# A change to a kernel

A Trainium2 kernel in raw Bass. Each change is traced through the code before it is run; then its result is given, and at the end why.

## The inputs

From the reference program:

~~~python
kernel_name = 'mk_sandwich_d1_jaxref_r4_3cd17d'
~~~

The reference program's inputs, by name, type and shape:

~~~text
L0_attn_x: float32 [4, 2048, 256]
L0_attn_qkv_w: float32 [768, 256]
L0_attn_proj_w: float32 [256, 256]
L0_attn_proj_b: float32 [256]
L0_attn_curvature: float32 [1, 4, 1, 1]
L0_ffn_ln_gamma: float32 [256]
L0_ffn_ln_beta: float32 [256]
L0_ffn_mu: float32 [256, 16, 16]
L0_ffn_scale: float32 [1]
L0_ffn_w1: float32 [16, 256, 64]
L0_ffn_b1: float32 [16, 64]
L0_ffn_w2: float32 [16, 64, 256]
L0_ffn_b2: float32 [16, 256]
~~~

## The kernel

This version passes the check below. Parts that the changes do not touch are left out, as marked.

~~~python
from contextlib import ExitStack
import concourse.bass as bass
from concourse import mybir
F32 = mybir.dt.float32
BF16 = mybir.dt.bfloat16
ALU = mybir.AluOpType
ACT = mybir.ActivationFunctionType
AX_X = mybir.AxisListType.X
B, T, C = 4, 2048, 256
P = 128
NT = T // P
H, HD = 16, 16
G = 4
NG = H // G
N_STD, N_COS, N_HYP = 6, 6, 4
E, S, HID = 16, 16, 64
SLOTS = E * S
KROWS = 6 * HD + 6
PW = HD + 1
HW3 = 3 * PW
QT = 512
NQT = T // QT
JB = QT // P
BIG = 1e30
LN_EPS = 1e-5
ARG_MIN = 1.0 + 1.1920929e-07
COS_G, MIX_G, STD_G, HYP_G = 2, 1, 0, 3
MAX_HEADS = {STD_G: 4, MIX_G: 2, COS_G: 0, HYP_G: 4}
UNITS = [(qt, kb) for qt in range(NQT) for kb in range(JB * (qt + 1))]
NU = len(UNITS)
PLAIN = [(g, qt, kb) for g in (COS_G, MIX_G, STD_G) for qt, kb in UNITS]
NP = len(PLAIN)
BSLOT = 2 * NP
NSLOT = B * BSLOT
NK = B * NU
HYP_FIRST, HYP_LAST = 6, NSLOT - 2
PERIOD = ("log", "root", "values", "dist", "logdist", "inverse")
PACE = 2
LOADING = {HYP_G: 40, MIX_G: 40, STD_G: 74}
STEPS, TIGHT = (0, 2, 3, 5, 6, 8, 9), (0, 1, 2, 2, 3, 4, 5)
SIDE_US, EARLY_US, EARLY = 2.1, 3.0, 6
TAKE_US, ADD_US, CHUNK_US, MISC_US = 0.68, 1.1, 0.6, 0.69
def stack_rows():
    rows, row = [], 0
    for n in (3, 2, 1):
        rows += [("k", HD * row, 0, HD * n), ("k", 6 * HD + row, 3 * HD, n)]
        rows += [("q", HD * to, HD * (3 - n), HD) for to in range(row, row + n)]
        rows.append(("q", 6 * HD + row, 3 * HD + 3 - n, n))
        row += n
    return rows
STACK_ROWS = stack_rows()
STACK_DMAS = len(STACK_ROWS)
def chain_steps(b, qt):
# ... lines 54 to 59 stand in the diff
    at, where = {}, {}
    for m, (what, n) in enumerate(order):
        s = HYP_FIRST + m * (HYP_LAST - HYP_FIRST) // (len(order) - 1)
        if (what, n) == ("values", NK - 1):
            s += 1
        if n >= 0:
            at.setdefault(s, []).append((what, n))
# ... lines 67 to 73 stand in the diff
        for h in range(G):
            s = where["log", n] - 4 + h // 2
            flow[s].append(("take", n, h))
            load[s] += TAKE_US
        load[where["root", n] + 1] += ADD_US
    for b in range(B):
        for qt in range(NQT):
            n = b * NU + UNITS.index((qt, 0))
            s = where["inverse", n - 1] + 3 if n else where["inverse", 0] - 1
            assert s + 1 <= where["inverse", n] + 1
            for h in range(G):
                flow[s + h // 2].append(("spread", b, qt, h))
                load[s + h // 2] += MISC_US
            chain[b, qt] = s - chain_steps(b, qt)[-1]
    ends = []
    for b in range(B):
        for g in range(NG):
            for qt in range(NQT):
                kb = JB * (qt + 1) - 1
# ... lines 93 to 99 stand in the diff
        assert tile < 2 or ends[tile - 2][0] + 1 < s
        flow[s + 1].append(("untranspose", tile))
        load[s + 1] += 2 * MISC_US
    tiles = []
    for b in range(B):
        for qt in range(NQT):
            for g in (HYP_G, STD_G, MIX_G):
                due = chain[b, qt] if g == HYP_G else plain_slot(b, g, qt, 0) - 3
                free = {HYP_G: (b - 1) * BSLOT + 2 * NP * 2 // 3, MIX_G: b * BSLOT, STD_G: b * BSLOT}[g]
                some = [("chunk", b, g, qt, j, c, h) for j in range(JB) for c in range(qt + 1)
                        for h in range(MAX_HEADS[g])]
                if g != HYP_G:
                    some += [("split", b, g, qt)] + [("rows", b, g, qt, hp) for hp in range(MAX_HEADS[g] // 2)]
                tiles.append((due, g, 0 if b == 0 else free + LOADING[g], some))
    s, left = 0, EARLY_US
    while tiles:
        ready = [t for t in tiles if t[2] <= s]
        if not ready:
            s += 1
            left = SIDE_US - load[s]
            continue
        tile = min(ready, key=lambda t: t[:2])
        tiles.remove(tile)
        for task in tile[3]:
            while left <= 0:
                s += 1
                left += (EARLY_US if s < EARLY else SIDE_US) - load[s]
            assert s <= tile[0], (task, s, tile[0])
            flow[s].append(task)
            left -= 2.0 if task[0] == "split" else CHUNK_US
    return flow, chain, ends
U = 4
FAC = 12
BANKED = ("chunk", "rows", "spread", "untranspose", "take")
def build_constants(nc, ctx, d):
# ... lines 135 to 138 left out
    k["identb"] = sb("identb", [P, P], BF16)
# ... lines 140 to 142 left out
    k["neg_lowb"] = sb("neg_lowb", [P, P], BF16)
# ... lines 144 to 149 left out
    k["root"] = sb("root", [P, N_HYP])
    return k
def block_constants(nc, ctx, k, d):
# ... lines 153 to 155 left out
    with nc.Block() as block:
        @block.sync
        def _(sp):
            sp.dma_start(k["curv"][:, :], d["curv"].partition_broadcast(P)).then_inc(curv_loaded, 16)
        @block.gpsimd
        def _(pool):
# ... lines 162 to 171 left out
            made(g.affine_select(out=k["ident"][:, :], in_=k["zero"][:, :], pattern=[[-1, P]],
                                 compare_op=ALU.not_equal, fill=1.0, base=0, channel_multiplier=1))
            made(g.affine_select(out=k["neg_up"][:, :], in_=k["zero"][:, :], pattern=[[1, P]],
                                 compare_op=ALU.is_ge, fill=-BIG, base=0, channel_multiplier=-1))
            made(g.affine_select(out=k["neg_upb"][:, :], in_=k["zero"][:, :], pattern=[[1, P]],
                                 compare_op=ALU.is_ge, fill=-BIG, base=0, channel_multiplier=-1))
            made(g.affine_select(out=k["pos_upb"][:, :], in_=k["zero"][:, :], pattern=[[1, P]],
                                 compare_op=ALU.is_ge, fill=BIG, base=0, channel_multiplier=-1))
            made(g.affine_select(out=k["neg_lowb"][:, :], in_=k["zero"][:, :], pattern=[[-1, P]],
                                 compare_op=ALU.is_ge, fill=-BIG, base=0, channel_multiplier=1))
            made(g.tensor_copy(k["identb"][:, :], k["ident"][:, :]))
        @block.vector
        def _(dve):
# ... lines 185 to 187 left out
        def _(act):
            act.wait_ge(inv_made, 1)
            nc.scalar.activation(k["root"][:, :], k["inv_c"][:, :], ACT.Sqrt)
def block_project(nc, k, d):
    ctx = ExitStack()
    with ctx:
# ... lines 194 to 197 left out
        def sem(name):
            return ctx.enter_context(nc.semaphore("a_" + name))
# ... lines 200 to 224 left out
        halves = [ps(f"half{u}") for u in range(4)]
# ... lines 226 to 230 left out
        w_loaded, x_loaded = sem("w_loaded"), sem("x_loaded")
        filled = sem("filled")
        x_free, bs_done, var_ready, std_ready, rstd_ready = map(
            sem, ["x_free", "bs_done", "var_ready", "std_ready", "rstd_ready"])
        xn_ready, xt_psum, xt_ready, qkv_done, rot_done, qk_ready, v_ready = map(
            sem, ["xn_ready", "xt_psum", "xt_ready", "qkv_done", "rot_done", "qk_ready", "v_ready"])
        roots_ready, fac_step = map(sem, ["roots_ready", "fac_step"])
        sc_done, hi_done, r_done, mid_done, lo_done, aug_done, tp_done, evq_done, evk_done = map(
            sem, ["sc_done", "hi_done", "r_done", "mid_done", "lo_done", "aug_done", "tp_done", "evq_done",
                  "evk_done"])
        v_stored, parts_stored = sem("v_stored"), sem("parts_stored")
        NW = 3
        with nc.Block() as block:
            @block.sync
            def _(sp):
# ... lines 246 to 264 left out
                with sp.Fori(0, B - 1) as b:
                    sequence(b, True)
                sequence(B - 1, False)
                sp.wait_ge(v_stored, 16 * B + 16)
                sp.wait_ge(parts_stored, 32 * B + 32)
            @block.gpsimd
            def _(pool):
# ... lines 272 to 284 left out
                with pool.Fori(0, B) as b:
                    with pool.Fori(0, NT // U) as m:
                        for u in range(U):
# ... lines 288 to 294 left out
                            g.tensor_tensor(qk[:, :, 1, :], t1[:, :, 1, :], t2[:, :, 0, :],
                                            ALU.subtract).then_inc(qk_ready, 1)
# ... lines 297 to 309 left out
            def _(dve):
# ... lines 311 to 315 left out
                with dve.Fori(0, B) as b:
# ... lines 317 to 362 left out
                    step(v.tensor_tensor(rest, aug, AP3[:, :, :, 0], ALU.subtract))
# ... lines 364 to 366 left out
                    step(v.tensor_tensor(AP3[:, :, :, 2], rest, AP3[:, :, :, 1], ALU.subtract))
                    assert steps[0] == FAC
                    with dve.Fori(0, NT // U) as m:
# ... lines 370 to 381 left out
                        for u in range(U):
# ... lines 383 to 385 left out
                            v.tensor_tensor(R[:, u, :, :], QKS[:, u, :, :], stv[u][:, :, 0, 0:HD],
                                            ALU.subtract).then_inc(r_done, 1)
                        for u in range(U):
                            i = b * NT + m * U + u
                            dve.wait_ge(mid_done, i + 1 + U)
                            v.tensor_tensor(stv[u][:, :, 2, 0:HD], R[:, u, :, :], stv[u][:, :, 1, 0:HD],
                                            ALU.subtract).then_inc(lo_done, 1)
# ... lines 393 to 399 left out
            def _(act):
# ... lines 401 to 410 left out
                with act.Fori(0, B) as b:
# ... lines 412 to 460 left out
            def _(pe):
# ... lines 462 to 468 left out
                with pe.Fori(0, B) as b:
# ... lines 470 to 492 left out
                    with pe.Fori(0, NT // U) as m:
                        pe.wait_ge(xt_ready, b * NT + NT + U)
                        pe.wait_ge(rot_done, b * NT + NT + U)
                        for u in range(U):
                            i = b * NT + m * U + u
                            pe.wait_ge(lo_done, i + 1 + U)
                            pe.wait_ge(hi_done, i + 1 + U)
                            pe.wait_ge(mid_done, i + 1 + U)
                            pe.wait_ge(aug_done, i + 1)
                            pe.wait_ge(evq_done, i + 1)
                            pe.wait_ge(evk_done, i + 1)
                            st_ = ST[:, u, :, :].rearrange("p (a x) w -> p a (x w)", x=2)
                            for qk in range(2):
                                bank = (tq_bank, tk_bank)[qk][u]
                                for a in range(H // 2):
                                    ins = t.transpose(bank[0:2 * HW3, a * P:(a + 1) * P], st_[:, 8 * qk + a, :],
                                                      k["identb"][:, :])
                            ins.then_inc(tp_done, 1)
VAR = 5
def layer_norm_stats(nc, dve, stats, st, b, var_ready, std_ready, rstd_ready):
    v = nc.vector
    pick = stats[:, :, :].rearrange("p n s -> p s n")
    v.tensor_tensor(st[:, 0, :], pick[:, 1, :], pick[:, 4, :], ALU.add).then_inc(var_ready, 1)
    v.tensor_tensor(st[:, 1, :], pick[:, 1, :], pick[:, 4, :], ALU.subtract).then_inc(var_ready, 1)
    v.tensor_tensor(st[:, 2, :], pick[:, 2, :], pick[:, 5, :], ALU.add).then_inc(var_ready, 1)
    dve.wait_ge(var_ready, b * VAR + 3)
    v.tensor_tensor(st[:, 4, :], st[:, 1, :], st[:, 1, :], ALU.mult).then_inc(var_ready, 1)
    dve.wait_ge(var_ready, b * VAR + 4)
    v.scalar_tensor_tensor(out=st[:, 3, :], in0=st[:, 4, :], scalar=C / 4.0, in1=st[:, 2, :], op0=ALU.mult,
                           op1=ALU.add).then_inc(var_ready, 1)
    dve.wait_ge(std_ready, b + 1)
    v.reciprocal(st[:, 5, :], st[:, 4, :]).then_inc(rstd_ready, 1)
    dve.wait_ge(rstd_ready, b * 2 + 1)
    v.scalar_tensor_tensor(out=st[:, 0, :], in0=st[:, 0, :], scalar=-0.5, in1=st[:, 5, :], op0=ALU.mult,
                           op1=ALU.mult).then_inc(rstd_ready, 1)
NTILE = B * NG * NQT
MSPLIT = 5
HYP_DVE, HYP_ACT = 5, 5
# ... lines 531 to 537 stand in the diff
    bank_of = {t: n for n, t in enumerate(banked)}
    splits = [t for t in order if t[0] == "split"]
    tile_of = {(b, g, qt): n for n, (_, b, g, qt) in enumerate(ends)}
    diag_hyp = [n for n in range(NK) if UNITS[n % NU][1] >= JB * UNITS[n % NU][0]]
    stack_at, stack_nth, v_at, v_nth = {}, {}, {}, {}
    place = {HYP_G: 0, COS_G: 1, MIX_G: 2, STD_G: 3}
    for b in range(B):
        for g in range(NG):
            stack_at[b, g] = place[g]
            stack_nth[b, g] = sum(x == place[g] for x in stack_at.values())
        place[HYP_G], place[MIX_G], place[STD_G] = place[MIX_G], place[STD_G], place[HYP_G]
        for i, g in enumerate((COS_G, MIX_G, STD_G)):
# ... lines 550 to 555 stand in the diff
            return ctx.enter_context(nc.sbuf_tensor("b_" + name, shape, dt))
        def ps(name, shape, dt=F32):
            return ctx.enter_context(nc.psum_tensor("b_" + name, shape, dt))
        def sem(name):
            return ctx.enter_context(nc.semaphore("b_" + name))
        KS = sb("KS", [P, NG, G, T], BF16)
        QS = sb("QS", [P, NG, G, T], BF16)
        E = sb("E", [P, 2, G, QT])
        EH = sb("EH", [P, 1, G, QT])
        A = sb("A", [P, 3, G, QT])
        M = sb("M", [P, G, QT])
        V = sb("V", [P, 3, NT, G * PW])
        OS = sb("OS", [P, 2, QT])
        YT = sb("YT", [P, 2, JB, G * HD])
        RZ = sb("RZ", [P, 2, JB * G])
        mxp = sb("mxp", [P, JB * G, NQT])
        mrow = sb("mrow", [P, JB * G])
        mres = sb("mres", [P, JB * G])
        mparts = sb("mparts", [P, 2, JB * G, 3], BF16)
        mhyp = sb("mhyp", [P, NT, G])
        hw = sb("hw", [P, 2, NT, G])
        score = [ps(f"score{i}", [P, 2, QT]) for i in range(2)]
        obank = [ps(f"out{i}", [P, QT]) for i in range(2)]
        sbank = [ps(f"side{i}", [P, QT]) for i in range(2)]
        stack_loaded = [sem(f"stack_loaded{s}") for s in range(NG)]
        v_loaded = [sem(f"v_loaded{i}") for i in range(3)]
        y_stored = [sem(f"y_stored{i}") for i in range(2)]
        s_ready, e_ready, x_ready, pv_done, pvh_done, os_ready, side_ready, side_free, banks_filled = map(
            sem, ["s_ready", "e_ready", "x_ready", "pv_done", "pvh_done", "os_ready", "side_ready",
                  "side_free", "banks_filled"])
        storing = sem("storing")
        rz_ready, split_step, least_done, hyp_dve, hyp_act, mask_step = map(
            sem, ["rz_ready", "split_step", "least_done", "hyp_dve", "hyp_act", "mask_step"])
# ... lines 589 to 594 stand in the diff
            return n // NP, *PLAIN[n % NP]
        def first_query(qt, kb):
            return max(0, kb - JB * qt) * P
        def hyp_tile(buf, n, half=None):
            c0 = first_query(*UNITS[n % NU])
            heads = slice(0, G) if half is None else slice(2 * half, 2 * half + 2)
            return buf[:, n % 3 if buf is A else 0, heads, c0:QT]
        with nc.Block() as block:
            @block.sync
            def _(sp):
                def load_stack(b, g, some=range(STACK_DMAS)):
                    at = stack_at[b, g]
                    for i in some:
                        side, to, row, rows = STACK_ROWS[i]
                        part = d["parts_h"][b, "qk".index(side), G * g:G * g + G, :, :]
                        if side == "k" or rows == HD:
                            src = part[:, row:row + rows, :].rearrange("h r t -> r h t")
                        else:
                            src = part[:, row, :].partition_broadcast(rows)
                        sp.dma_start((KS if side == "k" else QS)[to:to + rows, at, :, :], src
                                     ).then_inc(stack_loaded[at], 16)
                def load_v(b, g):
                    sp.dma_start(V[:, v_at[b, g], :, :], d["v_dram"][b, g, :, :, :]).then_inc(v_loaded[v_at[b, g]], 16)
                def wait_products(b, g):
                    if g == HYP_G:
                        sp.wait_ge(pvh_done, (b + 1) * NU + THREE)
                    else:
                        sp.wait_ge(pv_done, plain_slot(b, g, *UNITS[-1]) // 2 + 1 + TWO)
                def wait_scores(b, g):
                    if g == HYP_G:
                        sp.wait_ge(side_free, bank_of["take", (b + 1) * NU - 1, G - 1] + 1 + TWO)
                    else:
                        sp.wait_ge(s_ready, plain_slot(b, g, *UNITS[-1]) + 2)
                def store(tile):
                    _, b, g, qt = ends[tile]
                    sp.wait_ge(side_free, bank_of["untranspose", tile] + 1 + TWO)
                    sp.sem_inc(storing, 1)
                    sp.dma_start(
                        d["y_dram"][b, qt * QT:(qt + 1) * QT, 64 * g:64 * g + 64].rearrange("(j p) c -> p j c", p=P),
# ... lines 634 to 644 left out
                third = 2 * NP // 3
                for s in range(SLOTS_ALL):
                    b, at = s // BSLOT, s % BSLOT
                    for what, n in passes.get(s - 3, []):
                        if what == "values" and n % NU == NU - 1 and n + 1 < NK:
                            wait_products(n // NU, HYP_G)
                            load_v(n // NU + 1, HYP_G)
                    if b < B and at == third + 2:
                        wait_products(b, COS_G)
                        load_v(b, STD_G)
                    if b + 1 < B and at == 2 * third + 2:
                        wait_products(b, MIX_G)
                        load_v(b + 1, COS_G)
                    if 0 < b < B and at == 2:
                        wait_products(b - 1, STD_G)
                        load_v(b, MIX_G)
                    if b + 1 < B:
                        if at == third + 4:
                            wait_scores(b, COS_G)
                        if at == 2 * third + 2:
                            wait_scores(b, MIX_G)
                        paced(at, third + 4, b + 1, COS_G)
                        paced(at, 2 * third + 2, b + 1, HYP_G)
                    if 0 < b < B:
                        if at == 4:
                            wait_scores(b - 1, STD_G)
                            wait_scores(b - 1, HYP_G)
                        paced(at, 4, b, MIX_G)
                        paced(at, 4 + PACE * STACK_DMAS, b, STD_G)
                    for task in flow[s]:
                        if task[0] == "untranspose":
                            store(task[1])
                for i in range(2):
                    sp.wait_ge(y_stored[i], 16 + 16 * (NTILE // 2))
            @block.tensor
            def _(pe):
                t = nc.tensor
                pe.sem_inc(pv_done, TWO)
                pe.sem_inc(pvh_done, THREE)
                pe.wait_ge(banks_filled, 2)
                def scores(s):
                    b, g, qt, kb = plain_unit(s // 2)
                    half, at = s % 2, stack_at[b, g]
                    if (qt, kb, half) == (0, 0, 0):
                        pe.wait_ge(stack_loaded[at], stack_nth[b, g] * 16 * STACK_DMAS)
                    if (kb, half) == (0, 0) and g in (STD_G, MIX_G):
# ... lines 691 to 705 stand in the diff
                    tile = tile_of[b, g, qt]
                    if (qt, kb) == (0, 0):
                        pe.wait_ge(v_loaded[v_at[b, g]], v_nth[b, g] * 16)
                    if kb == 0:
                        before = [m for m, x in enumerate(ends) if (x[2] == HYP_G) == hyp and m < tile]
                        if before:
                            pe.wait_ge(os_ready, before[-1] + 1 + TWO)
                    if hyp:
# ... lines 714 to 719 stand in the diff
                        ins = t.matmul(obank[hyp][32 * h:32 * h + PW, c0:QT],
                                       V[:, v_at[b, g], kb, PW * h:PW * h + PW], probs[:, h, c0:QT],
                                       start=(kb == 0), stop=(kb == JB * (qt + 1) - 1))
                    ins.then_inc(pvh_done if hyp else pv_done, 1)
                def side_task(task):
                    if task[0] == "split":
                        return
                    n = bank_of[task]
                    out = sbank[n % 2]
                    pe.wait_ge(side_free, n - 2 + 1 + TWO)
                    if task[0] == "chunk":
                        _, b, g, qt, j, c, h = task
                        at = stack_at[b, g]
                        if (qt, j, c, h) == (0, 0, 0, 0):
                            pe.wait_ge(stack_loaded[at], stack_nth[b, g] * 16 * STACK_DMAS)
                        diag = c == qt
                        wide = (j + 1) * P if diag else QT
                        q = qt * QT + j * P
                        ins = t.matmul(out[:, 0:wide], QS[0:KROWS, at, h, q:q + P],
                                       KS[0:KROWS, at, h, c * QT:c * QT + wide], start=True, stop=not diag)
                        if diag:
                            mask = k["pos_upb"] if g == HYP_G else k["neg_upb"]
                            ins = t.matmul(out[:, j * P:(j + 1) * P], mask[:, :], k["identb"][:, :],
                                           start=False, stop=True)
                    elif task[0] == "take":
                        _, u, h = task
                        b, qt, kb = hyp_unit(u)
                        at = stack_at[b, HYP_G]
                        c0 = first_query(qt, kb)
                        ins = t.matmul(out[:, c0:QT], KS[0:KROWS, at, h, kb * P:(kb + 1) * P],
                                       QS[0:KROWS, at, h, qt * QT + c0:(qt + 1) * QT], start=True,
                                       stop=True)
                    elif task[0] == "rows":
                        _, b, g, qt, hp = task
                        m = splits.index(("split", b, g, qt))
                        pe.wait_ge(split_step, (m + 1) * MSPLIT)
                        for x in range(2):
                            for j in range(JB):
                                c = (x * JB + j) * P
                                ins = t.transpose(out[:, :].bitcast(BF16)[96:99, c:c + P],
                                                  mparts[:, m % 2, j * G + 2 * hp + x, :], k["identb"][:, :])
                    elif task[0] == "spread":
                        _, b, qt, h = task
                        pe.wait_ge(hyp_act, (b * NQT + qt + 1) * HYP_ACT)
                        for j in range(JB):
                            ins = t.matmul(out[:, j * P:(j + 1) * P],
                                           mhyp[:, qt * JB + j, h:h + 1].to_broadcast([P, P]), k["ident"][:, :],
                                           start=True, stop=True)
                    else:
                        tile = task[1]
                        pe.wait_ge(os_ready, tile + 1 + TWO)
                        for j in range(JB):
                            ins = t.transpose(out[:, j * P:(j + 1) * P], OS[:, tile % 2, j * P:(j + 1) * P],
                                              k["ident"][:, :])
                    ins.then_inc(side_ready, 1)
                scores(0)
                for s in range(SLOTS_ALL):
                    some = (len(flow[s]) + 1) // 2
                    if s + 1 < NSLOT:
# ... lines 779 to 786 stand in the diff
                        if what == "values":
                            values(n, True)
            @block.scalar
            def _(act):
                a = nc.scalar
                act.sem_inc(e_ready, TWO)
                a.preload_act_table_set("natural_log_exp_and_others")
                def largest_scores(b, qt, part):
                    n, m = (b * NQT + qt) * HYP_DVE, (b * NQT + qt) * HYP_ACT
                    j = slice(qt * JB, (qt + 1) * JB)
                    w0, w1 = hw[:, 0, j, :], hw[:, 1, j, :]
                    if part == 1:
                        act.wait_ge(hyp_dve, n + 2)
                        a.activation(w0, w0, ACT.Ln, bias=k["m_one"][:, :]).then_inc(hyp_act, 1)
                        act.wait_ge(hyp_act, m + 1)
                        a.activation(w0, w0, ACT.Exp, scale=0.5).then_inc(hyp_act, 1)
                    elif part == 3:
                        act.wait_ge(hyp_dve, n + 3)
                        a.activation(w1, w1, ACT.Ln).then_inc(hyp_act, 1)
                    elif part == 5:
                        act.wait_ge(hyp_dve, n + 5)
                        a.activation(w1, w1, ACT.Ln).then_inc(hyp_act, 1)
                        act.wait_ge(hyp_act, m + 4)
                        a.activation(mhyp[:, j, :], w1, ACT.Exp, scale=-1.0).then_inc(hyp_act, 1)
                def exp_plain(s):
                    n, half = s // 2, s % 2
                    c0 = first_query(*plain_unit(n)[2:])
                    if half == 0:
                        act.wait_ge(pv_done, n - 2 + 1 + TWO)
                    act.wait_ge(s_ready, s + 1)
                    a.activation(E[:, n % 2, 2 * half:2 * half + 2, c0:QT], score[half][:, :, c0:QT],
                                 ACT.Exp).then_inc(e_ready, 1)
                def log_of_square(n):
                    x = hyp_tile(EH, n)
                    act.wait_ge(sq_done, 2 * n + 2)
                    a.activation(x, x, ACT.Ln, bias=k["m_one"][:, :]).then_inc(ln1_done, 1)
                def root(n):
# ... lines 824 to 831 left out
                def log_of_distance(n):
                    act.wait_ge(ln2_done, n + 1)
                    for h in range(G):
                        x = A[:, n % 3, h, first_query(*UNITS[n % NU]):QT]
                        ins = a.activation(x, x, ACT.Ln, bias=k["eps_dis"][:, :], scale=k["root"][:, h:h + 1])
                    ins.then_inc(ln3_done, 1)
                def inverse(n):
# ... lines 839 to 845 left out
                PASS = {"log": log_of_square, "root": root, "values": hyp_values, "dist": distance,
                        "logdist": log_of_distance, "inverse": inverse}
                for s in range(SLOTS_ALL):
                    if s < NSLOT:
                        exp_plain(s)
                    for what, n in passes.get(s, []):
                        PASS[what](n)
                    for (b, qt), first in chain.items():
                        for part in (1, 3, 5):
                            if s - first == chain_steps(b, qt)[part]:
                                largest_scores(b, qt, part)
            @block.gpsimd
            def _(pool):
                g = nc.gpsimd
                pool.sem_inc(sum_pool, 1)
                def square(n, half):
                    if half == 0:
                        pool.wait_ge(sum_dve, n + 1)
                    else:
                        pool.wait_ge(sum_pool, n + 1)
                    pool.wait_ge(side_free, bank_of["take", n, 2 * half + 1] + 1 + TWO)
                    x = hyp_tile(A, n, half)
                    g.tensor_tensor(hyp_tile(EH, n, half), x, x, ALU.mult).then_inc(sq_done, 1)
                def add_root(n):
                    pool.wait_ge(root_done, n + 1)
                    x = hyp_tile(A, n, 1)
                    g.tensor_tensor(x, x, hyp_tile(EH, n, 1), ALU.add).then_inc(sum_pool, 1)
                def subtract(n, half):
                    b, qt, kb = hyp_unit(n)
                    hh, c0 = slice(2 * half, 2 * half + 2), first_query(qt, kb)
                    if kb == 0:
                        pool.wait_ge(side_free, bank_of["spread", b, qt, G - 1] + 1 + TWO)
                    pool.wait_ge(rec_done, n + 1)
                    x = hyp_tile(A, n, half)
                    ins = g.tensor_tensor(x, x, M[:, hh, c0:QT], ALU.subtract)
                    if kb >= JB * qt:
                        ins.then_inc(mask_step, 1)
                        pool.wait_ge(mask_step, 2 * diag_hyp.index(n) + half + 1)
                        x = A[:, n % 3, hh, c0:c0 + P]
# ... lines 885 to 899 stand in the diff
                dve.sem_inc(os_ready, TWO)
                dve.sem_inc(side_free, TWO)
                dve.sem_inc(sum_dve, 1)
                for bank in obank:
                    v.memset(bank[:, :], 0.0).then_inc(banks_filled, 1)
                def least_a(b, qt, part):
                    n, m = (b * NQT + qt) * HYP_DVE, (b * NQT + qt) * HYP_ACT
                    j = slice(qt * JB, (qt + 1) * JB)
                    w0, w1 = hw[:, 0, j, :], hw[:, 1, j, :]
                    if part == 0:
                        v.tensor_scalar(w1, mhyp[:, j, :], ARG_MIN, None, ALU.max).then_inc(hyp_dve, 1)
                        dve.wait_ge(hyp_dve, n + 1)
                        v.tensor_tensor(w0, w1, w1, ALU.mult).then_inc(hyp_dve, 1)
                    elif part == 2:
                        dve.wait_ge(hyp_act, m + 2)
                        v.tensor_tensor(w1, w1, w0, ALU.add).then_inc(hyp_dve, 1)
                    elif part == 4:
                        dve.wait_ge(hyp_act, m + 3)
                        v.tensor_tensor(w1, w1, k["root"][:, :].unsqueeze(1).to_broadcast([P, JB, G]),
                                        ALU.mult).then_inc(hyp_dve, 1)
                        dve.wait_ge(hyp_dve, n + 4)
                        v.tensor_scalar(w1, w1, 1e-6, None, ALU.add).then_inc(hyp_dve, 1)
                def add_root(n):
                    dve.wait_ge(root_done, n + 1)
                    x = hyp_tile(A, n, 0)
                    v.tensor_tensor(x, x, hyp_tile(EH, n, 0), ALU.add).then_inc(sum_dve, 1)
                def split(b, g, qt, before):
                    m = splits.index(("split", b, g, qt))
                    n = m * MSPLIT
                    nh = MAX_HEADS[g]
                    cols = mxp[:, :, :].rearrange("p (j h) c -> p j h c", h=G)[:, :, 0:nh, 0:qt + 1]
                    row = mrow[:, :].rearrange("p (j h) -> p j h", h=G)[:, :, 0:nh]
                    res = mres[:, :].rearrange("p (j h) -> p j h", h=G)[:, :, 0:nh]
                    part = mparts[:, m % 2, :, :].rearrange("p (j h) a -> p j h a", h=G)[:, :, 0:nh, :]
                    dve.wait_ge(side_free, before + 1 + TWO)
# ... lines 935 to 938 left out
                    v.tensor_tensor(res, row, part[:, :, :, 0], ALU.subtract).then_inc(split_step, 1)
# ... lines 940 to 942 left out
                    v.tensor_tensor(part[:, :, :, 2], res, part[:, :, :, 1], ALU.subtract).then_inc(split_step, 1)
                def side_task(task, before):
# ... lines 945 to 950 left out
                    if task[0] == "chunk":
                        _, b, g, qt, j, c, h = task
                        wide = (j + 1) * P if c == qt else QT
                        v.tensor_reduce(mxp[:, j * G + h, c:c + 1], src[:, 0:wide], AX_X,
                                        ALU.min if g == HYP_G else ALU.max).then_inc(side_free, 1)
                        if g == HYP_G and (j, c, h) == (JB - 1, qt, G - 1):
                            dve.wait_ge(side_free, n + 1 + TWO)
                            v.tensor_reduce(mhyp[:, qt * JB:(qt + 1) * JB, :].rearrange("p j h -> p (j h)"),
                                            mxp[:, :, 0:qt + 1], AX_X, ALU.min).then_inc(least_done, 1)
                            dve.wait_ge(least_done, b * NQT + qt + 1)
                    elif task[0] == "take":
                        _, u, h = task
                        if h == 0:
                            dve.wait_ge(pvh_done, u - 3 + 1 + THREE)
                        c0 = first_query(*UNITS[u % NU])
                        v.tensor_scalar(A[:, u % 3, h, c0:QT], src[:, c0:QT], ARG_MIN, None,
                                        ALU.max).then_inc(side_free, 1)
                    elif task[0] == "rows":
                        _, b, g, qt, hp = task
                        v.tensor_copy(QS[96:99, stack_at[b, g], 2 * hp:2 * hp + 2, qt * QT:(qt + 1) * QT],
                                      src[:, :].bitcast(BF16)[96:99, :].rearrange("p (h t) -> p h t", h=2)
                                      ).then_inc(side_free, 1)
                    elif task[0] == "spread":
                        _, b, qt, h = task
                        if b or qt:
                            dve.wait_ge(sub_done, 2 * (b * NU + UNITS.index((qt, 0))))
                        v.tensor_copy(M[:, h, :], src[:, :]).then_inc(side_free, 1)
                    else:
# ... lines 979 to 983 left out
                        v.tensor_tensor(YT[:, tile % 2, :, :].rearrange("p j (h e) -> p (j h) e", e=HD),
                                        o[:, :, 0:HD], RZ[:, tile % 2, :].unsqueeze(2).to_broadcast(
                                            [P, JB * G, HD]), ALU.mult).then_inc(side_free, 1)
                def evacuate(tile):
                    _, b, g, qt = ends[tile]
                    if g == HYP_G:
                        n = b * NU + UNITS.index((qt, JB * (qt + 1) - 1))
                        dve.wait_ge(pvh_done, n + 1 + THREE)
                    else:
                        n = plain_slot(b, g, qt, JB * (qt + 1) - 1) // 2
                        dve.wait_ge(pv_done, n + 1 + TWO)
                    v.tensor_copy(OS[:, tile % 2, :], obank[g == HYP_G][:, :]).then_inc(os_ready, 1)
                before = -1
                for s in range(SLOTS_ALL):
                    for what, n in passes.get(s - 1, []):
                        if what == "root":
                            add_root(n)
# ... lines 1001 to 1003 left out
                    for task in flow[s]:
                        side_task(task, before)
                        before = bank_of.get(task, before)
# ... lines 1007 to 1010 left out
def block_experts(nc, k, d):
    ctx = ExitStack()
    with ctx:
# ... lines 1014 to 1017 left out
        def sem(name):
            return ctx.enter_context(nc.semaphore("c_" + name))
# ... lines 1020 to 1028 left out
        w1 = sb("w1", [P, 2, E, HID])
        b1T = sb("b1T", [HID, E])
        w2 = sb("w2", [HID, E, C])
# ... lines 1032 to 1063 left out
        (weights, filled, prep, mu_psum, mu_root, x_loaded, y_loaded, out_stored) = map(
            sem, ["weights", "filled", "prep", "mu_psum", "mu_root", "x_loaded", "y_loaded", "out_stored"])
        (yt_psum, yt_ready, ao_psum, ao_ready, bs_done, var_ready, std_ready, rstd_ready) = map(
            sem, ["yt_psum", "yt_ready", "ao_psum", "ao_ready", "bs_done", "var_ready", "std_ready", "rstd_ready"])
        (n_ready, x2_ready, hn_step, hn_root, len_root, xn_a, xn_b, xn_ready) = map(
            sem, ["n_ready", "x2_ready", "hn_step", "hn_root", "len_root", "xn_a", "xn_b", "xn_ready"])
        (xnt_psum, xnt_ready, l_psum, l_ready, nmax_ready, ec_ready, ect_psum, ect_ready) = map(
            sem, ["xnt_psum", "xnt_ready", "l_psum", "l_ready", "nmax_ready", "ec_ready", "ect_psum", "ect_ready"])
        (cmax_ready, cmaxT_psum, cmaxT_ready, cmb_psum, d_sub, d_ready, si_psum, si_step) = map(
            sem, ["cmax_ready", "cmaxT_psum", "cmaxT_ready", "cmb_psum", "d_sub", "d_ready", "si_psum", "si_step"])
        (sit_psum, sit_ready, h_psum, h_ready, hg_ready, sot_psum, sot_ready, so_psum, so_ready) = map(
            sem, ["sit_psum", "sit_ready", "h_psum", "h_ready", "hg_ready", "sot_psum", "sot_ready", "so_psum",
                  "so_ready"])
        (fo_psum, fo_step, fo_ready, n2_ready, out_ready) = map(
            sem, ["fo_psum", "fo_step", "fo_ready", "n2_ready", "out_ready"])
        storing = sem("storing")
        NW = 10 + E
# ... lines 1081 to 1085 left out
        with nc.Block() as block:
            @block.sync
            def _(sp):
# ... lines 1089 to 1106 left out
                for e in range(E):
# ... lines 1108 to 1117 left out
                with sp.Fori(0, B - 1) as b:
# ... lines 1119 to 1123 left out
                store(B - 1)
                sp.wait_ge(out_stored, 16 * ND * (B + 1))
            @block.gpsimd
            def _(pool):
# ... lines 1128 to 1133 left out
                with pool.Fori(0, B) as b:
# ... lines 1135 to 1141 left out
            def _(dve):
# ... lines 1143 to 1159 left out
                with dve.Fori(0, B) as b:
# ... lines 1161 to 1241 left out
                    for m in range(ND):
                        t_ = slice(m * DC, (m + 1) * DC)
                        v.tensor_tensor(D[:, t_, :], L[:, t_, :], si_bank[1][:, 0:SLOTS].unsqueeze(1).to_broadcast(
                            [P, DC, SLOTS]), ALU.subtract).then_inc(d_sub, 1)
# ... lines 1246 to 1255 left out
                    v.tensor_tensor(HT[:, :].rearrange("h (e s) -> h e s", s=S),
                                    et_bank[1][0:HID, 0:SLOTS].rearrange("h (e s) -> h e s", s=S),
                                    b1T[:, :].unsqueeze(2).to_broadcast([HID, E, S]), ALU.add).then_inc(h_ready, 1)
# ... lines 1259 to 1286 left out
            def _(act):
# ... lines 1288 to 1298 left out
                with act.Fori(0, B) as b:
# ... lines 1300 to 1365 left out
            def _(pe):
# ... lines 1367 to 1374 left out
                with pe.Fori(0, B) as b:
# ... lines 1376 to 1446 left out
                    for e in range(E):
# ... lines 1448 to 1451 left out
                    for e in range(E):
# ... lines 1453 to 1470 left out
def build(nc, **d):
    with ExitStack() as ctx:
        d["parts"] = nc.dram_tensor("parts", (B, 2, H // 2, 2 * HW3, T), BF16, kind="Internal").ap()
        d["parts_h"] = d["parts"].rearrange("b q a (x r) t -> b q (a x) r t", x=2)
        d["v_dram"] = nc.dram_tensor("v_dram", (B, NG, P, NT, G * PW), F32, kind="Internal").ap()
        d["y_dram"] = nc.dram_tensor("y_dram", (B, T, C), F32, kind="Internal").ap()
# ... lines 1477 to 1481 left out
def kernel(**inputs):
# ... lines 1483 to 1509 left out
    args["out"] = nc.dram_tensor("out", (B, T, C), F32, kind="ExternalOutput").ap()
# ... lines 1511 to 1513 left out
~~~

## The check

Each version is built for the chip and then run in the instruction-level simulator with its race detector on. The run must end, and the outputs must be finite and agree with the reference within bounds. A version can fail by a data race, a semaphore race, a deadlock, NaN or inf, wrong values, a read of memory that it has not written, or a refusal by the build. The simulator fills memory that was never written with NaN and refuses most reads of bytes that still belong to an earlier tile. The race detector takes semaphore waits and drains, with what follows from them, as order. Queue order serves between TensorE's matmuls and transposes, except in the row-tile case below; on another engine it does not order a compute instruction's write after an earlier compute instruction's read, whatever the distance. It also counts as data races, when nothing orders them, two engines on one PSUM bank and 32-partition quadrant, reads included; two matmuls from different row tiles of one tiling mode into one bank and quadrant; and two Pool instructions in which different Q7 cores both read or both write the same 16 partitions, the cores being counted from each operand's start partition. A wait on an engine's compute instruction covers its earlier compute instructions. Most reads of SBUF or PSUM bytes last written under another tensor's name are refused, padding included.

## Change 1, to the kernel above

~~~diff
--- before.py
+++ after.py
@@ -54,6 +54,11 @@
     return TIGHT if (b, qt) == (0, 0) else STEPS
 def plain_slot(b, g, qt, kb):
     return b * BSLOT + 2 * PLAIN.index((g, qt, kb))
+def on_diagonal(n):
+    _, qt, kb = PLAIN[n % NP]
+    return kb >= JB * qt
+def product_slot(n):
+    return 2 * n + (3 if on_diagonal(n) else 2)
 def hyp_passes():
     order = [(what, n - 1 if what == "values" else n) for n in range(NK) for what in PERIOD]
     order.append(("values", NK - 1))
@@ -67,7 +72,7 @@
             where[what, n] = s
     return at, where
 def side_plan(where):
-    flow = {s: [] for s in range(NSLOT + 4)}
+    flow = {s: [] for s in range(NSLOT + 6)}
     load = {s: 0.0 for s in flow}
     chain = {}
     for n in range(NK):
@@ -93,7 +98,7 @@
                 if g == HYP_G:
                     s = where["values", b * NU + UNITS.index((qt, kb))] + 2
                 else:
-                    s = plain_slot(b, g, qt, kb) + 2
+                    s = product_slot(plain_slot(b, g, qt, kb) // 2)
                 ends.append((s + 1, b, g, qt))
     ends.sort()
     for tile, (s, *_) in enumerate(ends):
@@ -531,7 +536,7 @@
 def block_attend(nc, k, d):
     passes, where = hyp_passes()
     flow, chain, ends = side_plan(where)
-    SLOTS_ALL = NSLOT + 4
+    SLOTS_ALL = NSLOT + 6
     order = [t for s in range(SLOTS_ALL) for t in flow[s]]
     banked = [t for t in order if t[0] in BANKED]
     NB = len(banked)
@@ -550,6 +555,7 @@
             v_at[b, g], v_nth[b, g] = (3 * b + i) % 2, (3 * b + i) // 2 + 1
         v_at[b, HYP_G], v_nth[b, HYP_G] = 2, b + 1
     TWO, THREE = 2, 3
+    masked_halves = [s for s in range(NSLOT) if on_diagonal(s // 2)]
     ctx = ExitStack()
     with ctx:
         def sb(name, shape, dt=F32):
@@ -589,6 +595,7 @@
         sq_done, ln1_done, root_done, sum_dve, sum_pool, ln2_done, ln3_done, rec_done, sub_done = map(
             sem, ["sq_done", "ln1_done", "root_done", "sum_dve", "sum_pool", "ln2_done", "ln3_done", "rec_done",
                   "sub_done"])
+        masked = sem("masked")
         def hyp_unit(n):
             return n // NU, *UNITS[n % NU]
         def plain_unit(n):
@@ -691,15 +698,10 @@
                         pe.wait_ge(side_free, bank_of["rows", b, g, qt, MAX_HEADS[g] // 2 - 1] + 1 + TWO)
                     pe.wait_ge(e_ready, s - 2 + 1 + TWO)
                     c0 = first_query(qt, kb)
-                    masked = kb >= JB * qt
                     for x in range(2):
                         h = 2 * half + x
                         ins = t.matmul(score[half][:, x, c0:QT], KS[0:KROWS, at, h, kb * P:(kb + 1) * P],
-                                       QS[0:KROWS, at, h, qt * QT + c0:(qt + 1) * QT], start=True,
-                                       stop=not masked)
-                        if masked:
-                            ins = t.matmul(score[half][:, x, c0:c0 + P], k["neg_lowb"][:, :],
-                                           k["identb"][:, :], start=False, stop=True)
+                                       QS[0:KROWS, at, h, qt * QT + c0:(qt + 1) * QT], start=True, stop=True)
                     ins.then_inc(s_ready, 1)
                 def values(n, hyp):
                     b, g, qt, kb = (n // NU, HYP_G, *UNITS[n % NU]) if hyp else plain_unit(n)
@@ -714,6 +716,8 @@
                         pe.wait_ge(x_ready, n + 1)
                     else:
                         pe.wait_ge(e_ready, 2 * n + 2 + TWO)
+                        if kb >= JB * qt:
+                            pe.wait_ge(masked, masked_halves.index(2 * n + 1) + 1)
                     c0 = first_query(qt, kb)
                     probs = A[:, n % 3, :, :] if hyp else E[:, n % 2, :, :]
                     for h in range(G):
@@ -779,8 +783,9 @@
                         scores(s + 1)
                     for task in flow[s][:some]:
                         side_task(task)
-                    if s and s % 2 == 0 and s <= NSLOT:
-                        values(s // 2 - 1, False)
+                    for n in (s // 2 - 1, (s - 3) // 2):
+                        if 0 <= n < B * NP and s == product_slot(n):
+                            values(n, False)
                     for task in flow[s][some:]:
                         side_task(task)
                     for what, n in passes.get(s - 2, []):
@@ -885,15 +890,27 @@
                         ins = g.tensor_tensor(x, x, k["neg_up"][:, :].unsqueeze(1).to_broadcast([P, 2, P]),
                                               ALU.add)
                     ins.then_inc(sub_done, 1)
-                for n in range(NK + 1):
-                    if n:
-                        add_root(n - 1)
-                    if n < NK:
-                        square(n, 0)
-                        square(n, 1)
-                    if n:
-                        subtract(n - 1, 0)
-                        subtract(n - 1, 1)
+                def cut(s):
+                    n, half = s // 2, s % 2
+                    c0 = first_query(*plain_unit(n)[2:])
+                    x = E[:, n % 2, 2 * half:2 * half + 2, c0:c0 + P]
+                    pool.wait_ge(e_ready, s + 1 + TWO)
+                    g.affine_select(out=x, in_=x, pattern=[[0, 2], [1, P]], compare_op=ALU.is_ge, fill=0.0, base=0,
+                                    channel_multiplier=-1).then_inc(masked, 1)
+                for s in range(SLOTS_ALL):
+                    for what, n in passes.get(s - 1, []):
+                        if what == "root":
+                            add_root(n)
+                    if s - 1 in masked_halves:
+                        cut(s - 1)
+                    for half in range(2):
+                        for what, n in passes.get(s + 3 - half, []):
+                            if what == "log":
+                                square(n, half)
+                    for what, n in passes.get(s - 1, []):
+                        if what == "inverse":
+                            subtract(n, 0)
+                            subtract(n, 1)
             @block.vector
             def _(dve):
                 v = nc.vector
~~~

### Trace

1. The hunks in order.
 - `on_diagonal` and `product_slot` are new: unit n's product slot is 2n+3 on the diagonal, else 2n+2.
 - `flow` and `SLOTS_ALL` grow from NSLOT+4 to NSLOT+6.
 - `ends` uses `product_slot` for plain tiles.
 - `masked_halves` and the semaphore `masked` are new.
 - `scores` loses the `neg_lowb` matmul into `score`.
 - `values` gains a wait on `masked` before reading E.
 - The PE loop calls `values(n, False)` over a two-element tuple of candidates.
 - Pool gains `cut`, an in-place `affine_select` on E, and its hyperbolic work becomes slot-driven.

2. Sizes. NU = 4+8+12+16 = 40, NP = 120, BSLOT = 240, NSLOT = 960, NK = 160. The last plain unit is 479, whose `product_slot` is 961, and SLOTS_ALL = 966 reaches it. Product order over n: a diagonal n at 2n+3, then n+1 at 2n+4 or 2n+5, so slots strictly increase. After an off-diagonal n (2n+2), the next is at 2n+4 or later. The order closes.

3. `scores` without the mask: the two matmuls per half write separate x slices of `score[half]`, each with `start=True, stop=True`, and `ins.then_inc(s_ready, 1)` still sits on the last. The counts `s + 1` on ACT are unchanged. Forbidden scores now reach `ACT.Exp` unmasked. Could an inf survive? `affine_select` replaces rather than multiplies, with `fill=0.0`, so what it writes at a forbidden entry is zero; whether the run lets an overflowed entry reach `cut` is left open.

4. `cut`: the condition is -p + q >= 0 with pattern `[[0, 2], [1, P]]`. E holds keys on partitions and queries along the free axis, starting at column c0 of the diagonal block, so q >= k is kept. That is the causal side. The operand is SBUF, which Pool may access. The wait `e_ready >= s + 1 + TWO` matches one increment per half above a base of 2, so exp(s) wrote the bytes first. Each Q7 core handles its own 16 partitions of the same rows, in place.

5. `values` waits `masked >= masked_halves.index(2n+1) + 1`. For unit 0, halves 0 and 1 have indices 0 and 1, so the wait is for 2. For unit 1, the wait is for 4. Pool issues cuts in ascending s, so the count names the right halves. Can Pool be stuck earlier? cut(1) is at Pool slot 2, and `square(0, 0)` comes at slot 3 (log 0 at slot 6). `take` of unit 0 starts at slot 2. No cycle appears here.

6. Pool reorder: passes are about 952/960 slots apart, six per unit. The position of log(n) is roughly five after root(n-1), so add_root(n-1) comes near log(n)-4, square(n, 0) at log(n)-3, square(n, 1) at log(n)-2, and subtract(n-1) near log(n). That keeps the removed loop's order: add_root, two squares, two subtracts. The waits `sum_dve`, `sum_pool`, `rec_done` and the `mask_step` counts go with their functions. This closes.

7. The PE dispatch: `for n in (s // 2 - 1, (s - 3) // 2):` with `if 0 <= n < B * NP and s == product_slot(n):`. Are the two candidates ever both valid? By hand:
 - s=2: (0, -1). product_slot(0) = 3, because (qt, kb) = (0, 0) is diagonal. Nothing is called.
 - s=3: 3//2-1 = 0 and (3-3)//2 = 0. Both equal 0, product_slot(0) = 3, so `values(0, False)` is called twice.
 - s=4: (1, 0). product_slot(1) = 5 and product_slot(0) = 3. Nothing.
 - s=5: 5//2-1 = 1 and (5-3)//2 = 1. `values(1, False)` is called twice.
 - An even slot 2n+2 with an off-diagonal n: candidates n and n-1; only n matches, so once.
 - s=961: 480-1 = 479 and 958//2 = 479. Twice.
 For every odd s = 2n+3, s//2-1 = n and (s-3)//2 = n. A tuple does not remove the repetition, so each diagonal unit's product is issued twice.

8. Consequence on `pv_done`. Each call ends in `ins.then_inc(pvh_done if hyp else pv_done, 1)`. After both calls for unit 0 the count is 2+2 = 4, while consumers expect 3. ACT's `act.wait_ge(pv_done, n - 2 + 1 + TWO)` for unit 2 (s=4) needs 3, which the first copy of values(0) gives. The second copy still reads `E[:, 0, ...]`, as `probs = E[:, n % 2, :, :]`.

9. Does anything else hold exp_plain(4) back? It also needs `s_ready >= 5`, from scores(4). PE issues scores(4) at slot 3 (`scores(s + 1)`) before both values(0) calls. So after the first copy's increment ACT may write `E[:, 0, 0:2, :]` for unit 2 while the second copy's matmuls read it. No semaphore orders that write after those reads. This is a read by TensorE and a write by ScalarE on the same SBUF bytes; the Trainium skill's architecture page states the engines synchronize only through semaphores.

10. The next unit is worse. exp_plain(6), for unit 3, needs pv_done >= 4, already given by the second copy of values(0). scores(6) is issued at PE slot 5 before values(1), and it waits `e_ready` 7, which exp(4) meets. Then exp(6) writes `E[:, 1, 0:2, :]` with nothing making it wait for values(1), which is unit 1's only consumer of that buffer.

11. The output bank as well: `evacuate` for the first COS_G tile has n=3 and needs pv_done >= 6. Four increments above the base of 2 are made by values(0) twice and values(1) twice. DVE may then copy `obank[0]` while values(2) and values(3) still write it. The PSUM page of the Trainium skill says an engine reading a bank and quadrant while TensorE writes it is a collision.

12. Values too: in a qt=0 tile, kb=0 restarts with `start=True` on each copy, but kb=1..3 accumulate twice, for both the value columns and the normalizing column. Diagonal keys would weigh double, a wrong output even on a lucky schedule.

13. Could a hang come first? The excess `pv_done` only releases waits sooner, since `wait_ge` is met by a larger count. The `os_ready` waits in values are repeated on the second call and are already met. All `pv_done` increments after the initial one come from one in-order matmul stream, so no competing incrementer appears. A plan assertion in `side_plan` could only be tested by computing the whole schedule, and the printed lines show no violated one.

14. Ranking. The repeated diagonal product is certain from the index arithmetic. Its earliest effect is the unordered E write of exp_plain(4) against the second values(0), early in the attention block. The early bank evacuation follows soon after. The forecast is a data race.

Verdict before the run: it fails with a data race (chance of passing: 3 in 100).

### Result

The version failed with a data race.

~~~text
RaceCondition: Single-core race (core 0)
WRITE(b_E) without proper synchronization with prior op READ(b_E) which is PE instruction #1455, but this WRITE is only synchronized with PE instructions through #1454.
Prior Instruction I-1763 :  PE Matmult wait:S[b_masked]>=2 out=[dt.float32@b_out0_set:[[512, 17], [1, 512]]] in=[dt.float32@b_E_set:[[4096, 128], [1, 512]], dt.float32@b_V_set:[[3264, 128], [1, 17]]] start_tensor_calc=True stop_tensor_calc=False tile_size=(128, 32) tile_position=(0, 0) 
Current Instruction I-15651 : ACT Activation wait:S[b_s_ready]>=5 out=[dt.float32@b_E_set+256:[[4096, 128], [512, 2], [1, 256]]] in=[dt.float32@b_score0_set+256:[[1024, 128], [512, 2], [1, 256]], 0, 1, 0] func=ActivationFunctionType.Exp  update:S[b_e_ready]++1
~~~

## Trying a fix

Steps 7 to 9 found this. The ACT write waiting `b_s_ready` >= 5 is `exp_plain(4)`, at `b_E_set+256` because unit 2 has c0 = 256. PE #1455, I-1763, begins the repeated `values(0, False)`; ACT is ordered only through #1454. Each unit needs one call.

~~~diff
--- before.py
+++ after.py
@@ -784,7 +784,7 @@
                     for task in flow[s][:some]:
                         side_task(task)
-                    for n in (s // 2 - 1, (s - 3) // 2):
-                        if 0 <= n < B * NP and s == product_slot(n):
-                            values(n, False)
+                    n = s // 2 - 1
+                    if 0 <= n < B * NP and s == product_slot(n):
+                        values(n, False)
                     for task in flow[s][some:]:
                         side_task(task)
~~~

Both 2n+2 and 2n+3 give n from `s // 2 - 1`, so each unit is issued once, up to unit 479 at slot 961, and `pv_done` again counts units. The delayed diagonal products, the `masked` waits and the slot-driven Pool order now run for the first time. Pool reaches `cut(2n+1)` one slot before its product, and `evacuate` precedes the next tile's wait if the left-out dispatch goes by `ends`. Overflowed scores are a smaller risk. Chance of passing: 87 in 100.

The patched version passed the check.

The pass confirms that one call per unit cures the fault, with no wait added and no part of the change given up; it was not run on a chip. The forecast's "now run for the first time" is too wide: in the failing run PE already waited for `masked` at unit 0's delayed product. Its remark on `evacuate` rests on left-out lines. No run tested the `masked` or Pool hunks alone.

## Why change 1 failed

The count that releases a buffer must not reach the awaited value before the buffer's last read. Here `pv_done` counts units, so it must rise once per unit, after that unit's last read. `act.wait_ge(pv_done, n - 2 + 1 + TWO)` rests on that. Before the change `values(s // 2 - 1, False)` ran only at even slots, once per unit, and kept the rule.

A chip would be harmed: the architecture page of the Trainium skill says engines synchronize only through semaphores, and by the code the second copies with kb > 0 also accumulate again, whatever the timing (not run).

The trace in hindsight. The forecast was right, and by the true cause. Step 7's hand trip at s=3 decided it, and step 9 named the reported pair.

Step 10 is false where it calls values(1) "unit 1's only consumer of that buffer": `cut(2)` and `cut(3)` also read and write `E[:, 1]` through `out=x, in_=x`.

Step 11's count of 6 is right, but its early evacuation, which step 14 repeats, is doubtful. By `ends` the first COS_G tile belongs to slot 10, after DVE's tasks of slot 9, and `flow[9]` holds at least the first two spreads (`where["inverse", 0] - 1` is 9). PE therefore issues a side task after `values(3)` in that slot, and its `side_ready`, if the left-out lines of `side_task` wait for it, already orders the copy after both units. The lines that place `evacuate` are left out too.

No run showed step 12's doubled sums. The patched version's pass settles, for the simulator, the doubts about unmasked `Exp`, the `masked` counts and the Pool reorder in steps 3 to 6.

To carry over. When a change replaces a direct call by a loop over candidate indices, evaluate every candidate for each parity of the slot and check that no two that pass the guard are the same. A repeated call here adds a semaphore increment that can release a buffer while a product still reads it.
